# Four gated cross-attention layers, each followed by an expert feed-forward stage

A Trainium2 kernel in Tile, and a series of changes to it. Each change is traced through the code, then its result is given.

Sixteen residual tiles `xb` stay in SBUF while four layers each add a gated cross-attention and a gated feed-forward result. In layers 0 and 1, `Routing` sorts the tokens by expert into blocks of 128 rows, and `sorted_experts` gathers each block's weights and tokens by indirect DMA from gpsimd, multiplies on TensorE with `Silu` on ScalarE, and scatters the rows to `results`. Weights rotate through the four slots of tag `w` in `wp`, token rows through five `xr` slots, and all PSUM banks through the eight slots of tag `ps`. Blocks from `few` on run only inside `tc.If(used > few)`, where `again` lets later blocks refill the branch's two weight tiles; the first `few` blocks always run, after the branch. Tile places the semaphores and hands a slot on once its tile's last reader is done.

## The inputs

The reference program's inputs, by name, type and shape:

~~~text
x: float32 [16, 128, 256]
ctx_1024: float32 [16, 128, 256]
fside_Bx1xSxS2_0: float32 [16, 1, 128, 128]
mask_BxSxS2_bk0: bool [16, 128, 128]
mask_BxS2_bk0: bool [16, 128]
g_xattn: float32 [4]
g_ffn: float32 [4]
L0_xattn_Wq: float32 [256, 256]
L0_xattn_bq: float32 [256]
L0_xattn_Wk: float32 [256, 256]
L0_xattn_bk: float32 [256]
L0_xattn_Wv: float32 [256, 256]
L0_xattn_bv: float32 [256]
L0_xattn_Wo: float32 [256, 256]
L0_xattn_bo: float32 [256]
L0_ffn_router_w: float32 [8, 256]
L0_ffn_gate_w: float32 [8, 704, 256]
L0_ffn_up_w: float32 [8, 704, 256]
L0_ffn_down_w: float32 [8, 256, 704]
L1_xattn_Wq: float32 [256, 256]
L1_xattn_bq: float32 [256]
L1_xattn_Wk: float32 [256, 256]
L1_xattn_bk: float32 [256]
L1_xattn_Wv: float32 [256, 256]
L1_xattn_bv: float32 [256]
L1_xattn_Wout: float32 [256, 256]
L1_xattn_bout: float32 [256]
L1_ffn_gate_w: float32 [8, 256]
L1_ffn_gate_bias: float32 [8]
L1_ffn_w1: float32 [8, 512, 256]
L1_ffn_w2: float32 [8, 256, 512]
L1_ffn_w3: float32 [8, 512, 256]
L1_ffn_sw1: float32 [512, 256]
L1_ffn_sw2: float32 [256, 512]
L1_ffn_sw3: float32 [512, 256]
L2_xattn_Wq: float32 [256, 256]
L2_xattn_bq: float32 [256]
L2_xattn_Wk: float32 [256, 256]
L2_xattn_bk: float32 [256]
L2_xattn_Wv: float32 [256, 256]
L2_xattn_bv: float32 [256]
L2_xattn_Wo: float32 [256, 256]
L2_xattn_bo: float32 [256]
L2_ffn_phi_w: float32 [2048, 256]
L2_ffn_phi_b: float32 [2048]
L2_ffn_expert_w: float32 [64, 256, 256]
L2_ffn_expert_b: float32 [64, 256]
L3_xattn_W_Q: float32 [256, 1024]
L3_xattn_W_K: float32 [256, 1024]
L3_xattn_W_V: float32 [256, 1024]
L3_xattn_W_O: float32 [1024, 256]
L3_ffn_Wq: float32 [256, 512]
L3_ffn_bq: float32 [512]
L3_ffn_bn_gamma: float32 [64]
L3_ffn_bn_beta: float32 [64]
L3_ffn_sub_key0: float32 [32, 32]
L3_ffn_sub_key1: float32 [32, 32]
L3_ffn_expert_down: float32 [256, 256]
L3_ffn_expert_up: float32 [256, 256]
~~~

## The kernel

This version passes the check below. Parts that the changes do not touch are left out, as marked.

~~~python
from contextlib import ExitStack
import numpy as np
import concourse.bacc as bacc
import concourse.bass as bass
import concourse.tile as tile
from concourse import mybir
from concourse._compat import with_exitstack
from concourse.bass_utils import run_bass_kernel_spmd
from concourse.masks import make_identity
F32 = mybir.dt.float32
I32 = mybir.dt.int32
BF16 = mybir.dt.bfloat16
AF = mybir.ActivationFunctionType
ALU = mybir.AluOpType
AX = mybir.AxisListType
P = 128
B, S, D = 16, 128, 256
NH = 16
NG, GT = 4, 512
ENGINES = {mybir.EngineType.PE, mybir.EngineType.Activation, mybir.EngineType.DVE, mybir.EngineType.Pool}
HUGE = 2.0 ** 100
SENT = -1.0e30
FOUND = 1.0e30
WSLOT = 4352
# ... lines 25 to 29 left out
def flamingo_gated(ctx: ExitStack, tc: tile.TileContext, a, out):
    nc = tc.nc
    const = ctx.enter_context(tc.tile_pool(name="const", bufs=1))
    resid = ctx.enter_context(tc.tile_pool(name="resid", bufs=1))
    xtp = ctx.enter_context(tc.tile_pool(name="xtp", bufs=4))
    wp = ctx.enter_context(tc.tile_pool(name="wp", bufs=4))
    small = ctx.enter_context(tc.tile_pool(name="small", bufs=6))
    row = ctx.enter_context(tc.tile_pool(name="row", bufs=4))
    psum = ctx.enter_context(tc.tile_pool(name="psum", bufs=8, space=bass.MemoryType.PSUM))
    def bank(name):
        return psum.tile([P, 512], F32, tag="ps", name=name)
    def broadcast(ap, n):
        return ap.rearrange("(o n) -> o n", o=1).to_broadcast([P, n])
    xb = [resid.tile([P, D], F32, tag=f"x{b}", name=f"x{b}") for b in range(B)]
    def load_x(b):
        nc.sync.dma_start(out=xb[b], in_=a["x"][b])
    for b in range(2):
        load_x(b)
    gates = const.tile([P, 8], F32, name="gates")
# ... lines 49 to 51 left out
    def gate_x(layer):
        return gates[:, layer : layer + 1]
    def gate_f(layer):
        return gates[:, 4 + layer : 5 + layer]
    ident = const.tile([P, P], F32, name="ident")
    make_identity(nc, ident)
    nhalf = const.tile([P, 1], F32, name="nhalf")
    nc.gpsimd.memset(nhalf, -0.5)
    ones = const.tile([P, P], F32, name="ones")
    nc.gpsimd.memset(ones, 1.0)
    before = const.tile([P, P], F32, name="before")
# ... lines 63 to 65 left out
    def counting(n, step, name):
        i = const.tile([P, n], I32, name=f"{name}i")
        nc.gpsimd.iota(i, pattern=[[step, n]], base=0, channel_multiplier=0)
        f = const.tile([P, n], F32, name=name)
        nc.vector.tensor_copy(f, i)
        return f
# ... lines 72 to 74 left out
    parti = const.tile([P, 1], I32, name="parti")
    nc.gpsimd.iota(parti, pattern=[[0, 1]], base=0, channel_multiplier=1)
    part = const.tile([P, 1], F32, name="part")
    nc.vector.tensor_copy(part, parti)
    pari = const.tile([P, 1], I32, name="pari")
    nc.vector.tensor_scalar(pari, parti, 4, 1, ALU.arith_shift_right, ALU.bitwise_and)
    parity = const.tile([P, 2], F32, name="parity")
    nc.vector.tensor_copy(parity[:, 1:2], pari)
    nc.vector.tensor_scalar(parity[:, 0:1], parity[:, 1:2], -1.0, 1.0, ALU.mult, ALU.add)
    part1 = const.tile([P, 1], F32, name="part1")
    nc.vector.tensor_scalar(part1, part, 1.0, None, ALU.add)
    sparei = const.tile([P, NBLK1], I32, name="sparei")
    nc.gpsimd.iota(sparei, pattern=[[P, NBLK1]], base=2 * B * S + 1, channel_multiplier=1)
    spare = const.tile([P, NBLK1], F32, name="spare")
# ... lines 89 to 92 left out
    def load_slot(src, cols, name, queue=nc.sync):
        t = wp.tile([P, WSLOT], F32, tag="w", name=name)
        queue.dma_start(out=t[:, 0:cols], in_=src)
        return t
    aw = {}
    def load_attention(layer):
        t = wp.tile([P, WSLOT], F32, tag="w", name=f"aw{layer}")
# ... lines 100 to 136 left out
    ctxp = ctx.enter_context(tc.tile_pool(name="ctxp", bufs=2))
    ctxT = {}
    def load_context(g):
        t = ctxp.tile([P, 2, GT], F32, tag="ctxT", name="ctxT")
        nc.sync.dma_start(out=t, in_=a["ctxT"][:, :, g * GT : (g + 1) * GT])
        ctxT[g] = t
# ... lines 143 to 147 left out
    def rsqrt(dst, src, eps):
        n = src.shape[-1]
        ve = small.tile([P, n], F32, tag=f"ve{n}", name="ve")
        nc.gpsimd.tensor_scalar(ve, src, eps, 1.0, ALU.add, ALU.mult)
        nc.gpsimd.tensor_tensor(dst, ve, nhalf.to_broadcast([P, n]), ALU.pow)
    def mean_rstd(src, eps=1e-5):
        st = small.tile([P, 6], F32, tag="st", name="st")
        nc.vector.bn_stats(out=st, in_=src)
        mv = small.tile([P, 2], F32, tag="mv", name="mv")
        nc.vector.bn_aggr(out=mv, in_=st)
        rs = small.tile([P, 1], F32, tag="rs", name="rs")
        rsqrt(rs, mv[:, 1:2], eps)
        return mv, rs
    def transposed(src, dst):
        pt = bank("pt")
        for c in range(2):
            nc.tensor.transpose(pt[:, c * P : (c + 1) * P], src[:, c * P : (c + 1) * P], ident)
        nc.scalar.copy(dst, pt[:, 0:256].rearrange("p (c t) -> p c t", c=2))
    class Norm:
        def __init__(self, into, keep=None, store=None):
            self.into, self.keep, self.store = into, keep, store
            self.known, self.rows = {}, {}
        def stats(self, b):
            self.known[b] = mean_rstd(xb[b])
        def apply(self, b):
            mv, rs = self.known.pop(b)
            xn = self.keep[b] if self.keep is not None else row.tile([P, D], F32, tag="xn", name="xn")
            nc.vector.tensor_scalar(xn, xb[b], mv[:, 0:1], rs, ALU.subtract, ALU.mult)
            if self.store is not None:
                nc.sync.dma_start(out=self.store[b * S : (b + 1) * S, :], in_=xn)
            self.rows[b] = xn
        def turn(self, b):
            transposed(self.rows.pop(b), self.into(b))
        def whole(self, b):
            self.stats(b)
            self.apply(b)
            self.turn(b)
    def in_groups(tiles, n, make):
        def into(b):
            if b % n == 0:
                tiles[b // n] = make()
            return tiles[b // n][:, :, b % n * S : (b % n + 1) * S]
        return into
    def add_gated(b, ps, gate):
        nc.vector.scalar_tensor_tensor(xb[b], ps, gate, xb[b], ALU.mult, ALU.add)
    def pipeline(n, *stages):
        for t in range(n + len(stages) - 1):
            for k, stage in enumerate(stages):
                if 0 <= t - k < n:
                    stage(t - k)
    def xattn64(layer, wqk, wvo, bias, after=()):
        G = 2
# ... lines 200 to 203 left out
        with ExitStack() as es:
            gp = es.enter_context(tc.tile_pool(name=f"qkv{layer}", bufs=2))
            ap = es.enter_context(tc.tile_pool(name=f"att{layer}", bufs=2))
            kTs, qTs, vs, xnTs, probs, oTs = {}, {}, {}, {}, {}, {}
            def keys(g, c):
                if c == 0:
                    if g + 1 < NG:
                        load_context(g + 1)
                    kTs[g] = wp.tile([P, WSLOT], F32, tag="w", name="kT")[:, 0:4096].rearrange("p (c t) -> p c t", c=8)
# ... lines 213 to 218 left out
            def queries(g, c):
                if c == 0:
                    qTs[g] = gp.tile([P, 8, gt], F32, tag="qT", name="qT")
# ... lines 222 to 229 left out
            def value_rows(b, n):
                if n == 0:
                    vs[b] = gp.tile([P, NH * 64], F32, tag="v", name="v", bufs=3)
# ... lines 233 to 239 left out
            norm = Norm(in_groups(xnTs, G, lambda: gp.tile([P, 2, gt], F32, tag="xqT", name="xqT"))).whole
            def scores(b, half):
# ... lines 242 to 254 left out
                for j in range(2):
                    e = ap.tile([P, 4, S], F32, tag="e", name="e", bufs=8)
# ... lines 257 to 259 left out
                    mx = small.tile([P, 4], F32, tag="mx", name="mx")
# ... lines 261 to 264 left out
            def normalise(b):
                for e in probs[b][1].values():
                    rec = small.tile([P, 4], F32, tag="rec", name="rec")
                    nc.vector.tensor_reduce(rec, e, AX.X, ALU.add)
                    nc.vector.reciprocal(rec, rec)
                    nc.gpsimd.tensor_tensor(e, e, rec.unsqueeze(2).to_broadcast([P, 4, S]), ALU.mult)
            def turn(b, half):
                tiles = probs[b][1]
                for j in range(2):
# ... lines 274 to 277 left out
                    eT = ap.tile([P, 4, S], F32, tag="eT", name="eT", bufs=6)
                    nc.scalar.copy(eT, pe.rearrange("p (c q) -> p c q", c=4))
                    tiles[half, j] = eT
            def values(b, half):
                if half == 0:
                    oTs[b] = ap.tile([P, 8, S], F32, tag="oT", name="oT")
# ... lines 284 to 293 left out
            def output(b):
                oT = oTs.pop(b)
                po = bank("po")
                for k in range(8):
                    nc.tensor.matmul(po[:, 0:D], lhsT=oT[:, k, :], rhs=wo[:, k, :], start=(k == 0), stop=(k == 7))
                add_gated(b, po[:, 0:D], gate_x(layer))
            for t in range(B + 7 + len(after)):
                for half in range(2):
# ... lines 302 to 309 left out
                    if 0 <= t - 3 < B:
                        value_rows(t - 3, half)
                    if half == 0 and t < B:
                        norm(t)
                    if 0 <= t - 5 < B:
# ... lines 315 to 322 left out
    def xattn16(layer, bias=None, after=None, joining=None):
        w = aw[layer]
        G = 2
        gt = G * S
        after, logits, choose = after
        with ExitStack() as es:
            gp = es.enter_context(tc.tile_pool(name=f"qkv{layer}", bufs=2))
            ap = es.enter_context(tc.tile_pool(name=f"att{layer}", bufs=2))
            wq, wk, wo, bq, bk, tgbo = (w[k] for k in ("wq", "wk", "wo", "bq", "bk", "tgbo"))
            vbuf = []
            for n in range(3):
                v = gp.tile([P, 8, 48], F32, tag=f"v{n}", name="v", bufs=1)
# ... lines 335 to 337 left out
            def keys(g):
                b = g * G
                cT = ctxT[b // 4][:, :, b % 4 * S : (b % 4 + G) * S]
                kT = gp.tile([P, 2, 2, gt], F32, tag="kT", name="kT", bufs=3)
# ... lines 342 to 355 left out
            def value_rows(b):
# ... lines 357 to 366 left out
                )
                if b % 4 == 3 and (b // 4 + 2 <= NG or layer < 2):
                    load_context((b // 4 + 2) % NG)
            def queries(g):
                qT = gp.tile([P, 2, gt], F32, tag="qT", name="qT")
# ... lines 372 to 384 left out
            def fetch(b):
                src, picks, _ = joining
                joined[b] = []
                for i in range(picks):
                    y = gp.tile([P, D], F32, tag=f"got{i}", name=f"got{i}", bufs=4)
                    r0 = (i * B + b) * S
                    nc.sync.dma_start(out=y, in_=src[r0 : r0 + S, :])
                    joined[b].append(y)
            def join(b):
                if b + 3 < B:
                    fetch(b + 3)
                for i, y in enumerate(joined.pop(b)):
                    add_gated(b, y, joining[2](i, b))
            norm = Norm(in_groups(xnTs, G, lambda: gp.tile([P, 2, gt], F32, tag="xqT", name="xqT")))
            def output_bias(b):
                nc.gpsimd.tensor_tensor(xb[b], xb[b], tgbo, ALU.add)
            def scores(b):
# ... lines 402 to 411 left out
                mx = small.tile([P, NH], F32, tag="mx16", name="mx", bufs=3)
                scored[b] = [], mx
                for j in range(4):
                    sc = banks[j].rearrange("p (c k) -> p c k", c=4)
                    if bias is None:
                        nc.vector.tensor_reduce(mx[:, 4 * j : 4 * j + 4], sc, AX.X, ALU.max, negate=True)
                    else:
                        e = ap.tile([P, 4, S], F32, tag="e", name="e", bufs=12)
# ... lines 420 to 427 left out
            def exps(b):
                tiles, mx = scored.pop(b)
                sums[b] = small.tile([P, NH], F32, tag="sums", name="sums", bufs=3)
                probs[b] = []
                for j, sc in enumerate(tiles):
                    e = sc
                    if bias is None:
                        e = ap.tile([P, 4, S], F32, tag="e", name="e", bufs=8)
# ... lines 436 to 442 left out
            def normalise(b):
                rec = sums.pop(b)
                nc.vector.reciprocal(rec, rec)
                if bias is not None:
                    nc.vector.tensor_scalar(rec, rec, added.pop(b)[1], None, ALU.mult)
                for j, e in enumerate(probs[b]):
                    r = rec[:, 4 * j : 4 * j + 4].unsqueeze(2).to_broadcast([P, 4, S])
                    nc.gpsimd.tensor_tensor(e, e, r, ALU.mult)
            def turn(b):
                for j, e in enumerate(probs[b]):
# ... lines 453 to 455 left out
                    eT = ap.tile([P, 4, S], F32, tag="eT", name="eT", bufs=8)
                    if bias is None and j % 2 == 0:
                        nc.vector.tensor_copy(eT, pe.rearrange("p (c q) -> p c q", c=4))
                    else:
                        nc.scalar.copy(eT, pe.rearrange("p (c q) -> p c q", c=4))
                    probs[b][j] = eT
            def values(b):
# ... lines 463 to 472 left out
                oT = ap.tile([P, 2, S], F32, tag="oT", name="oT")
                nc.scalar.copy(oT, av[:, 0:256].rearrange("p (c t) -> p c t", c=2))
                heads[b] = oT
            def output(b):
                oT = heads.pop(b)
                outs[b] = bank("po")
                for k in range(2):
                    nc.tensor.matmul(outs[b][:, 0:D], lhsT=oT[:, k, :], rhs=wo[:, k, :], start=(k == 0), stop=(k == 1))
            def add(b):
                add_gated(b, outs.pop(b)[:, 0:D], gate_x(layer))
            added = {}
            bias_load = bias_make = None
            if bias is not None:
                bias_load, make = bias
                def bias_make(b):
                    added[b] = make(b)
            sign = 1.0 if bias is None else -1.0
            if joining is not None:
                for b in range(3):
                    fetch(b)
            stages = (
# ... lines 494 to 496 left out
                (7, add),
                (0, join if joining is not None else None),
                (0, norm.stats),
                (7, after.stats),
# ... lines 501 to 513 left out
            )
            with tc.manual_schedule(engines=ENGINES):
                for t in range(-1, B + 9):
                    for lag, stage in stages:
                        if stage == value_rows:
                            if t % 2 and (t + 1) // 2 < B // G:
                                keys((t + 1) // 2)
                            if t % 2 == 0 and 0 < t // 2 <= B // G:
                                queries(t // 2 - 1)
                        if stage is not None and 0 <= t - lag < B:
                            stage(t - lag)
    def norm_stage(keep=None):
        xnT = {}
        return Norm(in_groups(xnT, 4, lambda: xtp.tile([P, 2, GT], F32, tag="xnT", name="xnT")), keep), xnT
    def pick_mask(pool, vals, best, k, mask):
        top = pool.tile([P, 8], F32, tag="top", name="top")
        nc.vector.memset(top, SENT)
        nc.vector.tensor_copy(top[:, 0:k], best[:, 0:k])
        rep = pool.tile([P, 16], F32, tag="rep", name="rep")
        nc.vector.match_replace(out=rep, in_to_replace=top, in_values=vals, imm_value=FOUND)
        nc.vector.tensor_scalar(mask, rep[:, 0:8], FOUND, None, ALU.is_equal)
    class Routing:
        def __init__(self, layer, pool, npicks, nblk, wr):
            self.layer, self.pool, self.nblk, self.wr = layer, pool, nblk, wr
            self.masks = [pool.tile([P, B, 8], F32, tag=f"mask{i}", name=f"mask{i}") for i in range(npicks)]
            self.all = self.masks[0]
            if npicks > 1:
                self.all = pool.tile([P, B, 8], F32, name="maskall")
            self.cum = pool.tile([P, B + 1, 8], F32, name="cum")
            nc.gpsimd.memset(self.cum[:, 0, :], 0.0)
        def logits(self, b, xT):
            pr = bank("pr")
            for k in range(2):
                nc.tensor.matmul(pr[:, 0:8], lhsT=xT[:, k, :], rhs=self.wr[:, k, :], start=(k == 0), stop=(k == 1))
            return pr[:, 0:8]
        def choose(self, b, vals):
            best = self.pool.tile([P, 8], F32, tag="best", name="best", bufs=2)
            nc.vector.max(out=best, in_=vals)
            pick_mask(self.pool, vals, best, 1, self.masks[0][:, b, :])
            if len(self.masks) > 1:
                pick_mask(self.pool, vals, best, 2, self.all[:, b, :])
                nc.vector.tensor_tensor(self.masks[1][:, b, :], self.all[:, b, :], self.masks[0][:, b, :], ALU.subtract)
            nc.vector.tensor_tensor(self.cum[:, b + 1, :], self.cum[:, b, :], self.all[:, b, :], ALU.add)
        def solve(self):
            nblk, cum = self.nblk, self.cum
            with tc.tile_pool(name=f"solve{self.layer}", bufs=1) as pool:
                self.fill(pool, nblk, cum)
        def fill(self, pool, nblk, cum):
            pn = bank("pn")
# ... lines 563 to 571 left out
            over = pool.tile([P, 8, 16], F32, name="over")
            ends = []
            for i in range(4):
                t = pool.tile([P, 16], F32, tag=f"ends{i}", name=f"ends{i}")
# ... lines 576 to 587 left out
            place = pool.tile([P, B, 8], F32, name="place")
# ... lines 589 to 593 left out
            at = pool.tile([P, n, B], F32, name="at")
            for i, m in enumerate(self.masks):
                own = pool.tile([P, B, 8], F32, tag="own", name="own")
                nc.vector.tensor_tensor(own, place, m, ALU.mult)
                nc.vector.tensor_reduce(at[:, i, :], own, AX.X, ALU.add)
            ati = pool.tile([P, n * B], I32, name="ati")
            nc.vector.tensor_copy(ati, at.rearrange("p n b -> p (n b)"))
            blki = pool.tile([P, n * B], I32, name="blki")
            nc.vector.tensor_scalar(blki, ati, 7, None, ALU.arith_shift_right)
            rowi = pool.tile([P, n * B], I32, name="rowi")
            nc.vector.tensor_scalar(rowi, ati, P - 1, None, ALU.bitwise_and)
            blk = pool.tile([P, n * B], F32, name="blk")
            nc.vector.tensor_copy(blk, blki)
            row = pool.tile([P, n * B], F32, name="row")
            nc.vector.tensor_copy(row, rowi)
            inblk = pool.tile([P, n * B, nblk], F32, name="inblk")
            nc.vector.tensor_tensor(
                inblk, blk.unsqueeze(2).to_broadcast([P, n * B, nblk]),
                count[:, 0:nblk].unsqueeze(1).to_broadcast([P, n * B, nblk]), ALU.is_equal,
            )
            high = pool.tile([P, n * B, nblk], BF16, name="high")
            nc.vector.tensor_tensor(
                high, inblk, tiles[:, 0 : n * B].unsqueeze(2).to_broadcast([P, n * B, nblk]), ALU.mult
            )
            low = pool.tile([P, n * B, nblk], BF16, name="low")
            nc.vector.tensor_scalar(low, inblk, part1, None, ALU.mult)
            found = bank("found")
            for i in range(n * B):
                hot = pool.tile([P, P], BF16, tag="hot", name="hot", bufs=4)
                nc.vector.tensor_scalar(hot, count, row[:, i : i + 1], None, ALU.is_equal)
                for k, t in enumerate((high, low)):
                    nc.tensor.matmul(
                        found[:, 0:nblk], lhsT=hot, rhs=t[:, i, :],
                        start=(i == 0 and k == 0), stop=(i == n * B - 1 and k == 1),
                    )
            tok = pool.tile([P, nblk], I32, name="tok")
            nc.vector.tensor_scalar(tok, found[:, 0:nblk], -1.0, None, ALU.add)
            self.source = self.pool.tile([P, nblk], I32, name="source")
            nc.vector.tensor_scalar(self.source, tok, B * S - 1, None, ALU.bitwise_and)
            idle = pool.tile([P, nblk], F32, name="idle")
            nc.vector.scalar_tensor_tensor(idle, found[:, 0:nblk], 0.0, spare[:, 0:nblk], ALU.is_equal, ALU.mult)
            self.target = self.pool.tile([P, nblk], I32, name="target")
            nc.vector.tensor_tensor(self.target, tok, idle, ALU.add)
            past = pool.tile([P, nblk, 8], F32, name="past")
            nc.vector.tensor_tensor(
                past, end[:, 8:16].unsqueeze(1).to_broadcast([P, nblk, 8]),
                count[:, 0:nblk].unsqueeze(2).to_broadcast([P, nblk, 8]), ALU.is_le,
            )
            expert = pool.tile([P, nblk], F32, name="expert")
            nc.vector.tensor_reduce(expert, past, AX.X, ALU.add)
            nc.vector.tensor_scalar(expert, expert, 7.0, float(P), ALU.min, ALU.mult)
            self.rows = self.pool.tile([P, nblk], I32, name="rows")
            nc.vector.tensor_scalar(self.rows, expert, part, None, ALU.add)
            self.used = self.pool.tile([P, 1], I32, name="used")
            nc.vector.tensor_copy(self.used, end[:, 15:16])
    def sorted_experts(routing, src, inter, few, lead=None):
        layer, nblk = routing.layer, routing.nblk
        nic = (inter + P - 1) // P
        width = 4 * inter + nic * D
        table = src.rearrange("e p c -> (e p) c")
        cuts = [(i0, min(256, inter - i0)) for i0 in range(0, inter, 256)]
        with ExitStack() as es:
            mp = es.enter_context(tc.tile_pool(name=f"moe{layer}", bufs=2))
            weights, again, tokens, hidden, hiddenT = {}, {}, {}, {}, {}
            def fetch(out, of, rows, j):
                nc.gpsimd.indirect_dma_start(
                    out=out, out_offset=None, in_=of,
                    in_offset=bass.IndirectOffsetOnAxis(ap=rows[:, j : j + 1], axis=0),
                )
            def load(j):
                load_weights(j)
                load_tokens(j)
            def load_weights(j):
                w = again.get(j)
                if w is None:
                    w = wp.tile([P, WSLOT], F32, tag="w", name=f"we{layer}")
                fetch(w[:, 0:width], table, routing.rows, j)
                weights[j] = w
            def load_tokens(j):
                xr = mp.tile([P, D], F32, tag="xr", name="xr", bufs=5)
                fetch(xr, normed[layer], routing.source, j)
                tokens[j] = xr
            def turn_tokens(j):
                xT = mp.tile([P, 2, P], F32, tag="xT", name="xT")
                transposed(tokens[j], xT)
                tokens[j] = xT
            def gate_up(j, cut):
                i0, m = cut
                wgu = weights[j][:, 0 : 4 * inter].rearrange("p (g c i) -> p c g i", g=2, c=2)
                if i0 == 0:
                    hidden[j] = mp.tile([P, inter], F32, tag="h", name="h")
                pg = bank("pg")
                for k in range(2):
                    nc.tensor.matmul(
                        pg[:, 0 : 2 * m].rearrange("p (g i) -> p g i", g=2), lhsT=tokens[j][:, k, :],
                        rhs=wgu[:, k, :, i0 : i0 + m], start=(k == 0), stop=(k == 1),
                    )
                sg = mp.tile([P, 256], F32, tag="sg", name="sg", bufs=3)
                nc.scalar.activation(sg[:, 0:m], pg[:, 0:m], AF.Silu)
                nc.vector.tensor_tensor(hidden[j][:, i0 : i0 + m], sg[:, 0:m], pg[:, m : 2 * m], ALU.mult)
            def turn_hidden(j):
                h = hidden.pop(j)
                hT = mp.tile([P, nic, P], F32, tag="hT", name="hT")
                for c0 in range(0, nic, 4):
                    pt = bank("pt")
                    n = min(4, nic - c0)
                    for c in range(n):
                        m = min(P, inter - (c0 + c) * P)
                        nc.tensor.transpose(
                            pt[0:m, c * P : (c + 1) * P], h[:, (c0 + c) * P : (c0 + c) * P + m], ident
                        )
                    full = min(n, inter // P - c0)
                    nc.scalar.copy(hT[:, c0 : c0 + full, :], pt[:, 0 : full * P].rearrange("p (c t) -> p c t", c=full))
                    if full < n:
                        nc.vector.tensor_copy(hT[0:m, c0 + full, :], pt[0:m, full * P : n * P])
                hiddenT[j] = hT
            def down(j):
                wd = weights.pop(j)[:, 4 * inter : width].rearrange("p (c d) -> p c d", c=nic)
                hT = hiddenT.pop(j)
                pd = bank("pd")
                for ic in range(nic):
                    m = min(P, inter - ic * P)
                    nc.tensor.matmul(
                        pd[:, 0:D], lhsT=hT[0:m, ic, :], rhs=wd[0:m, ic, :], start=(ic == 0), stop=(ic == nic - 1)
                    )
                y = mp.tile([P, D], F32, tag="y", name="y", bufs=3)
                nc.vector.tensor_copy(y, pd[:, 0:D])
                i = nc.gpsimd.indirect_dma_start(
                    out=results[layer], in_=y, in_offset=None,
                    out_offset=bass.IndirectOffsetOnAxis(ap=routing.target[:, j : j + 1], axis=0),
                )
                tc.declare_no_dep(i.ins, group=f"results{layer}", reason="each row of results is written once")
                tc.add_to_no_dep_group(f"results{layer}", i.ins)
            def blocks(first, last, ahead):
                for t in range(first - 1, last + 1):
                    if ahead == 3 and first + 3 <= t + 3 < last:
                        load(t + 3)
                    if first <= t < last:
                        gate_up(t, cuts[0])
                    if first <= t - 1 < last:
                        turn_hidden(t - 1)
                    if first <= t + 1 < last:
                        turn_tokens(t + 1)
                    if first <= t < last:
                        for cut in cuts[1:]:
                            gate_up(t, cut)
                    if first <= t - 1 < last:
                        down(t - 1)
                    if ahead < 3 and first + 2 <= t + 1 < last:
                        load_weights(t + 1)
            for j in range(2):
                load(j)
            if lead is not None:
                lead()
            used = nc.values_load(
                routing.used[0:1, 0:1], min_val=1, max_val=nblk,
                skip_runtime_bounds_check_because="it only steers the branch",
            )
            with tc.If(used > few):
                for j in range(few, nblk):
                    load_tokens(j)
                for j in range(few, few + 2):
                    load_weights(j)
                for j in range(few, nblk - 2):
                    again[j + 2] = weights[few + (j - few) % 2]
                blocks(few, nblk, 2)
            load(2)
            blocks(0, few, 3)
    def shared_expert(t, inter, xnT, gate):
        nic = inter // P
        wgu = t[:, 0 : 4 * inter].rearrange("p (g c i) -> p g c i", g=2, c=2)
        wd = t[:, 4 * inter : 4 * inter + nic * D].rearrange("p (c d) -> p c d", c=nic)
        with tc.tile_pool(name="shared", bufs=2) as mp:
            hTs = {}
            def gate_up(g):
                hTs[g] = mp.tile([P, nic, GT], F32, tag="hT", name="hT")
                for ic in range(nic):
                    ps = [bank("pg"), bank("pu")]
                    for i in range(2):
                        for k in range(2):
                            nc.tensor.matmul(
                                ps[i], lhsT=wgu[:, i, k, ic * P : (ic + 1) * P], rhs=xnT[g][:, k, :],
                                start=(k == 0), stop=(k == 1),
                            )
                    sg = mp.tile([P, GT], F32, tag="sg", name="sg", bufs=3)
                    nc.scalar.activation(sg, ps[0], AF.Silu)
                    nc.vector.tensor_tensor(hTs[g][:, ic, :], sg, ps[1], ALU.mult)
            def down(g):
                hT = hTs.pop(g)
                for i in range(4):
                    pd = bank("pd")
                    for ic in range(nic):
                        nc.tensor.matmul(
                            pd[:, 0:D], lhsT=hT[:, ic, i * S : (i + 1) * S], rhs=wd[:, ic, :],
                            start=(ic == 0), stop=(ic == nic - 1),
                        )
                    add_gated(4 * g + i, pd[:, 0:D], gate)
            pipeline(NG, gate_up, down)
    def attention_ffn0():
        with tc.tile_pool(name="r0", bufs=1) as rp:
            wr = rp.tile([P, 2, 8], F32, name="wr0")
            nc.sync.dma_start(out=wr, in_=a["rw0"])
            routing = Routing(0, rp, 1, NBLK0, wr)
            vals = [rp.tile([P, 16], F32, tag=f"lg{i}", name=f"lg{i}") for i in range(2)]
            for t in vals:
                nc.gpsimd.memset(t, SENT)
            turned = {}
            def into(b):
                turned[b] = rp.tile([P, 2, P], F32, tag="rT", name="rT", bufs=2)
                return turned[b]
            def logits(b):
                nc.vector.tensor_copy(vals[b % 2][:, 0:8], routing.logits(b, turned.pop(b)))
            def choose(b):
                routing.choose(b, vals[b % 2])
            attention0((Norm(into, store=normed[0]), logits, choose))
            routing.solve()
            sorted_experts(routing, a["we0"], 704, FEW0)
        return results[0], 1, lambda i, b: gate_f(0)
    def attention_ffn1(joining):
        with tc.tile_pool(name="r1", bufs=1) as rp:
            wr = rp.tile([P, 2, 8], F32, name="wr1")
            nc.sync.dma_start(out=wr, in_=a["rw1"])
            gb = rp.tile([P, 8], F32, name="gb1")
            nc.sync.dma_start(out=gb, in_=broadcast(a["gb1"], 8))
            routing = Routing(1, rp, 2, NBLK1, wr)
            vals = [rp.tile([P, 16], F32, tag=f"lg{i}", name=f"lg{i}") for i in range(2)]
            for t in vals:
                nc.gpsimd.memset(t, SENT)
            weights = [const.tile([P, B], F32, tag=f"wt{i}", name=f"wt{i}") for i in range(2)]
            xnT = {}
            into = in_groups(xnT, 4, lambda: xtp.tile([P, 2, GT], F32, tag="xnT", name="xnT"))
            known = {}
            def logits(b):
                pr = routing.logits(b, xnT[b // 4][:, :, b % 4 * S : (b % 4 + 1) * S])
                red = small.tile([P, 1], F32, tag="red1", name="red")
                nc.vector.tensor_reduce(red, pr, AX.X, ALU.max, negate=True)
                lg = small.tile([P, 8], F32, tag="lg1", name="lg")
                tot = small.tile([P, 1], F32, tag="tot1", name="tot")
                nc.scalar.activation(lg, pr, AF.Exp, bias=red, accum_out=tot)
                known[b] = lg, tot
            def choose(b):
# ... lines 835 to 837 left out
                nc.vector.tensor_tensor(tot, tot, gate_f(1), ALU.mult)
                routing.choose(b, vals[b % 2])
                for t, m in zip(weights, routing.masks):
                    own = small.tile([P, 8], F32, tag="own1", name="own")
# ... lines 842 to 844 left out
            ws = load_slot(a["we1"][8], 3072, "ws")
            routing.solve()
            def shared():
                shared_expert(ws, 512, xnT, gate_f(1))
            sorted_experts(routing, a["we1"][0:8], 512, FEW1, shared)
        return results[1], 2, lambda i, b: weights[i][:, b : b + 1]
    def attention_ffn2(joining):
        with ExitStack() as es:
            kept = es.enter_context(ExitStack())
            kp = kept.enter_context(tc.tile_pool(name="keep", bufs=1))
            keep = [kp.tile([P, D], F32, tag=f"k{b}", name=f"k{b}") for b in range(B)]
            norm, xnT = norm_stage(keep)
            attention2((norm, None, None), joining)
            yp = es.enter_context(tc.tile_pool(name="soft", bufs=1))
            pb = yp.tile([P, 2048], F32, name="phib")
            nc.sync.dma_start(out=pb, in_=broadcast(a["phib"], 2048))
            phi = load_slot(a["phi"], 4096, "phi")[:, 0:4096].rearrange("p (c n) -> p c n", c=2)
            yt = [yp.tile([P, 2, D], F32, tag=f"yt{c}", name=f"yt{c}") for c in range(8)]
            top = yp.tile([P, B, 2, 32], F32, name="top")
            xtT, ews, ebs, xs, xsT = {}, {}, {}, {}, {}
            def load_experts(n):
                ews[n] = load_slot(a["ew2"][n], 4096, f"ew{n}")[:, 0:4096].rearrange("p (e c d) -> p e c d", e=8, c=2)
            def slots_norm(n, dp):
                for m in range(0 if n == 0 else n + 2, min(8, n + 3)):
                    load_experts(m)
                ebs[n] = dp.tile([P, 2, D], F32, tag="eb", name="eb", bufs=2)
# ... lines 871 to 882 left out
                t = dp.tile([P, 2, D], F32, tag="xs", name="xs", bufs=2)
                nc.vector.tensor_scalar(t, pt.rearrange("p (i d) -> p i d", i=2), -33000.0, 65000.0, ALU.max, ALU.min)
                mv = small.tile([P, 2, 2], F32, tag="mv2", name="mv2")
                for i in range(2):
                    st = small.tile([P, 6], F32, tag="st", name="st")
                    nc.vector.bn_stats(out=st, in_=t[:, i, :])
                    nc.vector.bn_aggr(out=mv[:, i, :], in_=st)
                rs = small.tile([P, 2], F32, tag="rs2", name="rs2")
                rsqrt(rs, mv[:, :, 1], 1e-5)
                nm = small.tile([P, 2], F32, tag="nm2", name="nm2")
# ... lines 893 to 896 left out
            def slots_turn(n, dp):
# ... lines 898 to 903 left out
                t = dp.tile([P, 4, P], F32, tag="xsT", name="xsT", bufs=2)
# ... lines 905 to 920 left out
            def fetch(n):
                cw = wp.tile([P, WSLOT], F32, tag="w", name="cw")[:, 0:4096].rearrange("p (i m) -> p i m", i=2)
                nc.sync.dma_start(out=cw, in_=spill[2 * n : 2 * n + 2].rearrange("i p m -> p i m"))
                for i in range(2):
                    cws[2 * n + i] = cw[:, i, :]
            with ExitStack() as es2:
                dp = es2.enter_context(tc.tile_pool(name="disp", bufs=3))
                acc, ds = {}, {}
                def dispatch(u):
                    hf, b = divmod(u, B)
                    lg = dp.tile([P, 1024], F32, tag="lg", name="lg", bufs=2)
# ... lines 932 to 942 left out
                    red = dp.tile([P, 32], F32, tag="red", name="red")
                    nc.vector.tensor_reduce(red, lv, AX.X, ALU.max)
                    d = dp.tile([P, 1024], F32, tag="d", name="d")
# ... lines 946 to 949 left out
                    tot = dp.tile([P, 32], F32, tag="tot", name="tot")
# ... lines 951 to 954 left out
                def gather(u):
# ... lines 956 to 965 left out
                    if b == B - 1:
                        xtT[hf] = dp.tile([P, 2, 1024], F32, tag="xtT", name="xtT", bufs=1)
# ... lines 968 to 980 left out
            with tc.tile_pool(name="comb", bufs=3) as cp:
                cTs, pos = {}, {}
                def combine(b):
                    cw = cws[b]
                    cv = cw.rearrange("t (n p) -> t n p", p=32)
                    red = cp.tile([P, 32], F32, tag="red", name="red")
# ... lines 987 to 991 left out
                    tot = cp.tile([P, 32], F32, tag="tot", name="tot")
# ... lines 993 to 995 left out
                def turn(u):
# ... lines 997 to 1002 left out
                    cTs[u] = cp.tile([P, 4, S], F32, tag="cT", name="cT", bufs=5)
                    nc.scalar.copy(cTs[u], pt.rearrange("p (c t) -> p c t", c=4))
                def spread(u):
# ... lines 1006 to 1009 left out
                    for c in range(4):
                        nc.tensor.matmul(
                            pos[b][:, 0:D], lhsT=cT[:, c, :], rhs=yt[2 * q + c // 2][:, c % 2, :],
                            start=(q == 0 and c == 0), stop=(q == 3 and c == 3),
                        )
                    if q == 3:
# ... lines 1016 to 1019 left out
                for u in range(4 * B + 2):
                    b, q = divmod(u, 4)
                    if q == 0:
                        if b % 2 == 0 and b + 4 < B:
                            fetch(b // 2 + 2)
                        if b + 2 < B:
# ... lines 1026 to 1030 left out
    def attention_ffn3():
        norm, xnT = norm_stage()
        attention3(after=[norm.whole])
        with ExitStack() as es:
            kp = es.enter_context(tc.tile_pool(name="pk", bufs=1))
            pp = es.enter_context(tc.tile_pool(name="pw", bufs=2))
# ... lines 1037 to 1040 left out
            par = kp.tile([P, 6], F32, name="par")
            nc.sync.dma_start(out=par, in_=a["par3"])
            key = kp.tile([P, 32], F32, name="key")
            nc.sync.dma_start(out=key, in_=a["keys3"])
            havg = kp.tile([P, P], F32, name="havg")
# ... lines 1046 to 1051 left out
            blk = kp.tile([P, 4], F32, name="blk")
# ... lines 1053 to 1055 left out
            half = kp.tile([P, 1], F32, name="half")
            nc.gpsimd.memset(half, 0.5)
            def inv_norm(dst, sumsq, n):
                nc.gpsimd.tensor_tensor(dst, sumsq, half.to_broadcast([P, n]), ALU.pow)
                nc.vector.tensor_scalar(dst, dst, 1e-12, None, ALU.max)
                nc.vector.reciprocal(dst, dst)
            k2 = kp.tile([P, 32], F32, name="k2")
            nc.vector.tensor_tensor(k2, key, key, ALU.mult)
            kn = kp.tile([P, 1], F32, name="kn")
            nc.vector.tensor_reduce(kn, k2, AX.X, ALU.add)
            inv_norm(kn, kn, 1)
            kd = kp.tile([P, P], F32, name="kd")
# ... lines 1068 to 1071 left out
            kdT = kp.tile([P, P], F32, name="kdT")
# ... lines 1073 to 1075 left out
            stats = kp.tile([P, 4, NG, 6], F32, name="stats")
            qT = []
            for g in range(NG):
                q = kp.tile([P, 4, GT], F32, tag=f"q{g}", name=f"q{g}")
# ... lines 1080 to 1088 left out
            mv = kp.tile([P, 4, 2], F32, name="mv3")
# ... lines 1090 to 1092 left out
            for b in range(B):
# ... lines 1094 to 1099 left out
                t = kp.tile([P, D], F32, tag=f"eh{b}", name="eh")
                nc.scalar.activation(t, pe[:, 0:D], AF.Gelu)
                eh.append(t)
            def head_mean(dst, src):
                s = kp.tile([P, 1], F32, tag="hs", name="hs")
                nc.vector.tensor_reduce(s, src, AX.X, ALU.add)
                pm = bank("pm")
                nc.tensor.matmul(pm[:, 0:1], lhsT=havg, rhs=s, start=True, stop=True)
                nc.vector.tensor_copy(dst, pm[:, 0:1])
            mean = kp.tile([P, 1], F32, name="mean")
            head_mean(mean, mv[:, :, 0])
            dev = kp.tile([P, 4], F32, name="dev")
# ... lines 1112 to 1114 left out
            var = kp.tile([P, 1], F32, name="var")
            head_mean(var, dev)
            gain = kp.tile([P, 1], F32, name="gain")
            rsqrt(gain, var, 1e-5)
            nc.vector.tensor_tensor(gain, gain, par[:, 4:5], ALU.mult)
            shift = kp.tile([P, 1], F32, name="shift")
            nc.vector.tensor_tensor(shift, mean, gain, ALU.mult)
            nc.vector.tensor_tensor(shift, par[:, 5:6], shift, ALU.subtract)
            scored = [kp.tile([P, 16, 36], F32, tag=f"sc{i}", name=f"sc{i}") for i in range(3)]
# ... lines 1124 to 1126 left out
            def score(b):
                q = qT[b // 4][:, :, (b % 4) * S : (b % 4 + 1) * S]
                both = ctxp.tile([P, 2, 4, S], F32, tag="ctxT", name="both")
# ... lines 1130 to 1135 left out
                rn = pp.tile([P, 16], F32, tag="rn", name="rn", bufs=3)
# ... lines 1137 to 1145 left out
            def pick(b):
                rn, sc = norms.pop(b), raw.pop(b)
                nc.vector.reciprocal(rn, rn)
                w = pp.tile([P, 16, 32], F32, tag="wgt", name="wgt", bufs=3)
                for h in range(16):
                    nc.scalar.activation(w[:, h, :], sc[:, h, 0:32], AF.Exp, scale=rn[:, h : h + 1])
                best = pp.tile([P, 16, 8], F32, tag="best", name="best")
# ... lines 1153 to 1155 left out
                rep = pp.tile([P, 16, 36], F32, tag="rep", name="rep", bufs=1)
# ... lines 1157 to 1161 left out
                tot = pp.tile([P, 16], F32, tag="tot", name="tot")
# ... lines 1163 to 1166 left out
                both = pp.tile([P, 8], F32, tag="both", name="both")
                nc.vector.tensor_tensor(both, tv[:, :, 0], tv[:, :, 1], ALU.mult)
                w0 = pp.tile([P, 8, 8], F32, tag="w0", name="w0")
                nc.vector.tensor_tensor(w0, wv[:, :, 0, 0:8], both.unsqueeze(2).to_broadcast([P, 8, 8]), ALU.mult)
                far = pp.tile([P, 8], F32, tag="far", name="far")
                nc.vector.tensor_reduce(far, wv[:, :, 0, 8:32], AX.X, ALU.add)
                nc.vector.tensor_tensor(far, far, tv[:, :, 0], ALU.mult)
                rest = pp.tile([P, 1], F32, tag="rest", name="rest", bufs=3)
                nc.vector.tensor_reduce(rest, far, AX.X, ALU.add)
                pr = pp.tile([P, 8, 8, 32], F32, tag="pr", name="pr")
# ... lines 1177 to 1181 left out
            def mix(b):
                pr, rest = picked.pop(b)
                we = bank("we")
                for h in range(8):
                    nc.tensor.matmul(
                        we[:, 0:D], lhsT=ident, rhs=pr[:, h].rearrange("p i k -> p (i k)"), start=(h == 0), stop=(h == 7)
                    )
                    if h == 0:
                        nc.tensor.matmul(we[:, D - 1 : D], lhsT=ident, rhs=rest, start=False, stop=False)
                ew = pp.tile([P, D], F32, tag="ew", name="ew")
                nc.vector.tensor_tensor(ew, eh[b], we[:, 0:D], ALU.mult)
                mixed[b] = ew
            def apply(b):
                eT = pp.tile([P, 2, P], F32, tag="eT", name="eT")
# ... lines 1196 to 1210 left out
    def attention1(after, joining):
        load_attention(1)
        with tc.tile_pool(name="rel", bufs=3) as rp:
            loaded = {}
            def load(b):
                m = rp.tile([P, S], a["mask"].dtype, tag="m", name="m")
                nc.sync.dma_start(out=m, in_=a["mask"][b])
                r = rp.tile([P, S], F32, tag="r", name="r")
                nc.sync.dma_start(out=r, in_=a["rel"][b])
                loaded[b] = m, r
            def make(b):
                m, r = loaded.pop(b)
                mf = rp.tile([P, S], F32, tag="mf", name="mf")
                nc.gpsimd.tensor_scalar(mf, m, -1.0, HUGE, ALU.add, ALU.mult)
                f = rp.tile([P, 1], F32, tag="f", name="f")
# ... lines 1226 to 1228 left out
                return r, f
            xattn16(1, (load, make), after, joining)
    def attention3(after):
        wa = load_slot(a["wqk3"], 4096, "wqk3", nc.gpsimd)
        wb = load_slot(a["wvo3"], 4096, "wvo3", nc.gpsimd)
        with tc.tile_pool(name="kpm", bufs=1) as rp:
            m = rp.tile([P, B, S], a["mask_k"].dtype, name="mk")
            nc.sync.dma_start(out=m, in_=a["mask_k"].unsqueeze(0).to_broadcast([P, B, S]))
            def bias(b):
                mf = rp.tile([P, S], F32, tag="mf", name="mf", bufs=2)
                nc.vector.tensor_scalar(mf, m[:, b, :], -HUGE, None, ALU.mult)
                return mf
            xattn64(3, wa, wb, bias, after)
    def attention0(after):
        xattn16(0, after=after)
    def attention2(after, joining):
        load_attention(2)
        xattn16(2, after=after, joining=joining)
    attention_ffn2(attention_ffn1(attention_ffn0()))
    attention_ffn3()
def _rows(w, c):
    n = w.shape[-1]
    return w.reshape(*w.shape[:-2], c, P, n).swapaxes(-3, -2).reshape(*w.shape[:-2], P, c * n)
def _head_slots(w):
    o = np.zeros((*w.shape[:-1], NH, 32), w.dtype)
    o[..., 0:16] = w.reshape(*w.shape[:-1], NH, 16)
    return o.reshape(*w.shape[:-1], NH * 32)
def _attention(wq, bq, wk, bk, wv, wo):
    return np.concatenate(
        [
            _rows(_head_slots(wq), 2), _rows(_head_slots(wk), 2), _rows(wv, 2), _rows(_head_slots(wo.T).T, 4),
            _head_slots(bq).reshape(4, P).T, _head_slots(bk).reshape(4, P).T,
        ],
        axis=-1,
    )
def _experts(gate, up, down):
    inter = gate.shape[1]
    nic = -(-inter // P)
    d = np.zeros((down.shape[0], nic * P, down.shape[1]), down.dtype)
    d[:, :inter] = down.swapaxes(1, 2)
    return np.concatenate([_rows(gate.swapaxes(1, 2), 2), _rows(up.swapaxes(1, 2), 2), _rows(d, nic)], axis=-1)
def layout(i):
# ... lines 1271 to 1274 left out
    arrays = dict(
# ... lines 1276 to 1305 left out
        par3=np.concatenate(
            [
                i["L3_ffn_bq"].reshape(4, P).T,
                np.tile(i["L3_ffn_bn_gamma"], 2)[:, None], np.tile(i["L3_ffn_bn_beta"], 2)[:, None],
# ... lines 1310 to 1315 left out
def kernel(**inputs):
    arrays = {f"in_{k}": v for k, v in layout(inputs).items()}
    nc = bacc.Bacc("TRN2", target_bir_lowering=False, num_devices=1)
    args = {
        k[3:]: nc.dram_tensor(k, v.shape, mybir.dt.from_np(v.dtype), kind="ExternalInput").ap()
        for k, v in arrays.items()
    }
    out = nc.dram_tensor("out_x", (B, S, D), F32, kind="ExternalOutput").ap()
# ... lines 1324 to 1328 left out
~~~

## The check

Each version is built for the chip and then run in the instruction-level simulator with its race detector on. The run must end, and the outputs must be finite and agree with the reference within bounds. A version can fail by a data race (a PSUM bank conflict among them), a semaphore race, a deadlock, NaN or inf, wrong values, a read of memory that it has not written, or a refusal by the build. The simulator fills memory that was never written with NaN and refuses most reads of bytes that still belong to an earlier tile. Tile gives a tile its slot at its first write; tiles of one tag take their slots in the order in which the code first writes them, while other ready work may be reordered; a deadlock over slots is found when the kernel is built.

## Change 1, to the kernel above

This one passes the check and is taken as given; some later changes start from it.

~~~diff
--- before.py
+++ after.py
@@ -739,7 +739,7 @@
                             gate_up(t, cut)
                     if first <= t - 1 < last:
                         down(t - 1)
-                    if ahead < 3 and first + 2 <= t + 1 < last:
+                    if ahead == 2 and first + 2 <= t + 1 < last:
                         load_weights(t + 1)
             for j in range(2):
                 load(j)
~~~

## Change 2, to the kernel above

~~~diff
--- before.py
+++ after.py
@@ -745,17 +745,12 @@
                 load(j)
             if lead is not None:
                 lead()
-            used = nc.values_load(
-                routing.used[0:1, 0:1], min_val=1, max_val=nblk,
-                skip_runtime_bounds_check_because="it only steers the branch",
-            )
+            used = nc.values_load(routing.used[0:1, 0:1], min_val=1, max_val=nblk, skip_runtime_bounds_check_because="x")
             with tc.If(used > few):
                 for j in range(few, nblk):
+                    if j < few + 2:
+                        load_weights(j)
                     load_tokens(j)
-                for j in range(few, few + 2):
-                    load_weights(j)
-                for j in range(few, nblk - 2):
-                    again[j + 2] = weights[few + (j - few) % 2]
                 blocks(few, nblk, 2)
             load(2)
             blocks(0, few, 3)
~~~

Inside the `tc.If`, the first two weight fetches are interleaved with the token fetches, and `again` is left empty, so later blocks take new `wp` tiles. Two things are to be checked: whether the four `wp` slots serve `weights[few + 2]` and later inside the branch while `weights[0]` and `weights[1]` stay live, and whether the five `xr` slots serve the branch's tokens beside `tokens[0]` and `tokens[1]`.

In layer 0 `lead` is None, and `for j in range(2):` has put `weights[0]` and `weights[1]` into two of the four slots of tag `w`. Their last readers are `down(0)` and `down(1)` in `blocks(0, few, 3)`, after the branch, so two slots are free. Inside, `load_weights(few)` and `load_weights(few + 1)` write new tiles, and with `again` empty `load_weights(t + 1)` writes a third for block `few + 2`, which the deleted loop `for j in range(few, nblk - 2):` implies is in the branch. A `tc.If` is scheduled as one discrete unit and needs its body's slots before it starts; a release by `down(few)` inside does not count. It wants three and finds two.

`down(0)` needs `gate_up` of block 0, whose `pg` bank and `h` tile are first written behind the branch's tiles of tags `ps` and `h`. The branch waits for `down(0)`, and `down(0)` waits for the branch.

`load_tokens(j)` still writes one `xr` tile per branch block, with three of five slots left beside `tokens[0]` and `tokens[1]`, as the passing kernel does. The build deadlocks on tag `w`.

Verdict: it deadlocks.

Result: the version deadlocked.

~~~text
DeadlockException: Deadlock detected!
Tile ctxT_4642 (needed by I-4643, InstDMACopy from kernel.py::141) is waiting for a slot of tag 'ctxT' (without tag= or offset=, a tile's tag is its name) of pool 'ctxp' (bufs=2); all of that tag's slots are held by ctxT_1788, ctxT_2326.
Tile we0_2805 (needed by I-2804, BassTileConditionalBlock from kernel.py::749) is waiting for a slot of tag 'w' of pool 'wp' (bufs=4); only 2 of that tag's slots are held (by we0_2781, we0_2789), but this control-flow block can't start until as many are free as its body uses.
If the tiles on a line above must be live at the same time, raise bufs= for their tag or give some of them another tag.
  line 1319, in kernel: with tile.TileContext(nc) as tc:
~~~

## Change 3, on top of change 1

~~~diff
--- before.py
+++ after.py
@@ -661,18 +661,11 @@
                     in_offset=bass.IndirectOffsetOnAxis(ap=rows[:, j : j + 1], axis=0),
                 )
             def load(j):
-                load_weights(j)
-                load_tokens(j)
-            def load_weights(j):
-                w = again.get(j)
-                if w is None:
-                    w = wp.tile([P, WSLOT], F32, tag="w", name=f"we{layer}")
+                w = wp.tile([P, WSLOT], F32, tag="w", name=f"we{layer}")
                 fetch(w[:, 0:width], table, routing.rows, j)
-                weights[j] = w
-            def load_tokens(j):
-                xr = mp.tile([P, D], F32, tag="xr", name="xr", bufs=5)
+                xr = mp.tile([P, D], F32, tag="xr", name="xr", bufs=3)
                 fetch(xr, normed[layer], routing.source, j)
-                tokens[j] = xr
+                weights[j], tokens[j] = w, xr
             def turn_tokens(j):
                 xT = mp.tile([P, 2, P], F32, tag="xT", name="xT")
                 transposed(tokens[j], xT)
@@ -724,9 +717,9 @@
                 )
                 tc.declare_no_dep(i.ins, group=f"results{layer}", reason="each row of results is written once")
                 tc.add_to_no_dep_group(f"results{layer}", i.ins)
-            def blocks(first, last, ahead):
+            def blocks(first, last):
                 for t in range(first - 1, last + 1):
-                    if ahead == 3 and first + 3 <= t + 3 < last:
+                    if first + 3 <= t + 3 < last:
                         load(t + 3)
                     if first <= t < last:
                         gate_up(t, cuts[0])
@@ -739,26 +732,17 @@
                             gate_up(t, cut)
                     if first <= t - 1 < last:
                         down(t - 1)
-                    if ahead == 2 and first + 2 <= t + 1 < last:
-                        load_weights(t + 1)
             for j in range(2):
                 load(j)
             if lead is not None:
                 lead()
-            used = nc.values_load(
-                routing.used[0:1, 0:1], min_val=1, max_val=nblk,
-                skip_runtime_bounds_check_because="it only steers the branch",
-            )
+            used = nc.values_load(routing.used[0:1, 0:1], min_val=1, max_val=nblk, skip_runtime_bounds_check_because="x")
             with tc.If(used > few):
                 for j in range(few, nblk):
-                    load_tokens(j)
-                for j in range(few, few + 2):
-                    load_weights(j)
-                for j in range(few, nblk - 2):
-                    again[j + 2] = weights[few + (j - few) % 2]
-                blocks(few, nblk, 2)
+                    load(j)
+                blocks(few, nblk)
             load(2)
-            blocks(0, few, 3)
+            blocks(0, few)
     def shared_expert(t, inter, xnT, gate):
         nic = inter // P
         wgu = t[:, 0 : 4 * inter].rearrange("p (g c i) -> p g c i", g=2, c=2)
~~~

Weight and token fetches merge into one `load`, `again` goes, `xr` drops from five buffers to three, and the branch loads all its blocks before `blocks(few, nblk)`. Two things are to be checked: whether the four `wp` slots serve every load in the branch while `weights[0]` and `weights[1]` stay live, and whether three `xr` slots serve those loads while `tokens[0]` and `tokens[1]` stay unread.

In layer 0 the loop `for j in range(2):` fills two of the four `w` slots with `weights[0]` and `weights[1]`, read last by `down(0)` and `down(1)` in `blocks(0, few)` after the branch. Inside the branch every `load(j)` writes a new `w` tile. The deleted `again` lines gave block `few + 2` the tile of block `few`; now blocks `few`, `few + 1` and `few + 2` make three tiles. The `tc.If` is one discrete unit whose slots must be free before it starts, and only two are.

The other two stay held: `gate_up` of block 0, which `down(0)` needs, first writes its `pg` bank and `h` tile behind the branch's tiles of the same tags. The branch waits for `down(0)`, which waits for the branch.

Tag `xr` holds a second fault. Of three slots, `tokens[0]` and `tokens[1]` keep two until `turn_tokens` in `blocks(0, few)`, leaving one for three blocks. `load` fetches into `w` before `xr`; either shortage alone keeps the branch from starting, so the build deadlocks.

Verdict: it deadlocks.

Result: the version deadlocked.

~~~text
DeadlockException: Deadlock detected!
Tile ctxT_4642 (needed by I-4643, InstDMACopy from kernel.py::141) is waiting for a slot of tag 'ctxT' (without tag= or offset=, a tile's tag is its name) of pool 'ctxp' (bufs=2); all of that tag's slots are held by ctxT_1788, ctxT_2326.
Tile we0_2805 (needed by I-2804, BassTileConditionalBlock from kernel.py::740) is waiting for a slot of tag 'w' of pool 'wp' (bufs=4); only 2 of that tag's slots are held (by we0_2781, we0_2789), but this control-flow block can't start until as many are free as its body uses.
If the tiles on a line above must be live at the same time, raise bufs= for their tag or give some of them another tag.
  line 1308, in kernel: with tile.TileContext(nc) as tc:
~~~

## Change 4, on top of change 1

~~~diff
--- before.py
+++ after.py
@@ -664,9 +664,7 @@
                 load_weights(j)
                 load_tokens(j)
             def load_weights(j):
-                w = again.get(j)
-                if w is None:
-                    w = wp.tile([P, WSLOT], F32, tag="w", name=f"we{layer}")
+                w = wp.tile([P, WSLOT], F32, tag="w", name=f"we{layer}")
                 fetch(w[:, 0:width], table, routing.rows, j)
                 weights[j] = w
             def load_tokens(j):
@@ -745,17 +743,12 @@
                 load(j)
             if lead is not None:
                 lead()
-            used = nc.values_load(
-                routing.used[0:1, 0:1], min_val=1, max_val=nblk,
-                skip_runtime_bounds_check_because="it only steers the branch",
-            )
+            used = nc.values_load(routing.used[0:1, 0:1], min_val=1, max_val=nblk, skip_runtime_bounds_check_because="x")
             with tc.If(used > few):
                 for j in range(few, nblk):
+                    if j < few + 2:
+                        load_weights(j)
                     load_tokens(j)
-                for j in range(few, few + 2):
-                    load_weights(j)
-                for j in range(few, nblk - 2):
-                    again[j + 2] = weights[few + (j - few) % 2]
                 blocks(few, nblk, 2)
             load(2)
             blocks(0, few, 3)
~~~

`load_weights` now always takes a new `wp` tile instead of consulting `again`, and the branch's first two weight fetches are interleaved with its token fetches. Two things are to be checked: whether a `wp` slot comes free inside the `tc.If` for `weights[few + 2]` while `weights[0]` and `weights[1]` wait for later use, and whether `load(2)` after the branch gets its slot whichever way the branch goes.

`load_weights` now calls `wp.tile` for every block, and the lines that mapped block `few + 2` onto `weights[few]` are gone. The branch therefore writes `weights[few]`, `weights[few + 1]` and, through `load_weights(t + 1)` in `blocks(few, nblk, 2)`, a third tile. In code order `down(few)` stands before that third load, but a `tc.If` is scheduled as one discrete unit and must find its slots before it starts. In layer 0 `weights[0]` and `weights[1]` hold two of four, so three are wanted and two are free.

The held slots end with `down(0)` and `down(1)` in `blocks(0, few, 3)`. Block 0's `pg` bank and `h` tile come behind the branch's tiles of tags `ps` and `h`, so `down(0)` needs the branch to go first, and the branch needs `down(0)`.

`load(2)` is written after the branch's `w` tiles. It needs one slot, and two would be free once the branch had ended or been skipped, so it adds no fault. The schedule never reaches it: the build deadlocks at the branch.

Verdict: it deadlocks.

Result: the version deadlocked.

~~~text
DeadlockException: Deadlock detected!
Tile ctxT_4642 (needed by I-4643, InstDMACopy from kernel.py::141) is waiting for a slot of tag 'ctxT' (without tag= or offset=, a tile's tag is its name) of pool 'ctxp' (bufs=2); all of that tag's slots are held by ctxT_1788, ctxT_2326.
Tile we0_2805 (needed by I-2804, BassTileConditionalBlock from kernel.py::747) is waiting for a slot of tag 'w' of pool 'wp' (bufs=4); only 2 of that tag's slots are held (by we0_2781, we0_2789), but this control-flow block can't start until as many are free as its body uses.
If the tiles on a line above must be live at the same time, raise bufs= for their tag or give some of them another tag.
  line 1317, in kernel: with tile.TileContext(nc) as tc:
~~~
